# A change to a kernel

A Trainium2 kernel in raw Bass. Each change is traced through the code before it is run; then its result is given, and at the end why.

## The inputs

From the reference program:

~~~python
kernel_name = 'mk_gnn_resnorm_d2_gnn_r8_86a6dd'
~~~

The reference program's inputs, by name, type and shape:

~~~text
x: float32 [6250, 48]
src: int32 [200000]
dst: int32 [200000]
edge_attr_40: float32 [200000, 40]
edge_weight: float32 [200000]
node_type_119: int32 [6250]
node_vec: float32 [6250]
L1_gnn_W1: float32 [48, 40]
L1_gnn_b1: float32 [48]
L1_gnn_W2: float32 [48, 48]
L1_gnn_b2: float32 [48]
L1_gnn_emb: float32 [119, 32]
L1_gnn_adaptW: float32 [32, 32]
L1_gnn_gamma: float32 [48]
L1_gnn_beta: float32 [48]
~~~

## The kernel

This version passes the check below. Parts that the changes do not touch are left out, as marked.

~~~python
from contextlib import ExitStack, contextmanager
from math import pi
import concourse.bass as bass
from concourse import mybir
F32 = mybir.dt.float32
BF16 = mybir.dt.bfloat16
U8 = mybir.dt.uint8
F8 = mybir.dt.float8e4
F16 = mybir.dt.float16
I32 = mybir.dt.int32
U32 = mybir.dt.uint32
ALU = mybir.AluOpType
ACT = mybir.ActivationFunctionType
AX = mybir.AxisListType.X
P = 128
# ... lines 16 to 28 left out
def gnn(nc, x, src, dst, edge_attr, edge_weight, node_type, node_vec, W1, b1, W2, b2, emb, adaptW, gamma, beta, out):
    N, H = x.shape
    E, R = edge_attr.shape
    G = emb.shape[1]
    NB = -(-N // P)
    LAST = N - (NB - 1) * P
    NP = NB * P
    SP_ = 125
    SPW = 112
    assert 0 < SPW < SP_ - 1
    ST = E // SP_
    assert SP_ * ST == E
    WD = H + 1 + G
    with ExitStack() as ctx:
        def sb(name, shape, dt=F32, c=ctx):
            return c.enter_context(nc.sbuf_tensor(name, shape, dt))
        def ps(name, shape, dt=F32, c=ctx):
            return c.enter_context(nc.psum_tensor(name, shape, dt))
# ... lines 47 to 53 left out
        def own_semaphores():
            before = nc.snapshot_sems()
            yield
            nc.all_engine_barrier()
            nc.clear_and_free_semaphores(nc.allocated_since(before))
# ... lines 59 to 68 left out
        GR = 2
        GB = P // GR
# ... lines 71 to 76 left out
        KG = NB * GR
# ... lines 78 to 92 left out
        assert SH * AL == P and ER * P - E <= HALO
# ... lines 94 to 96 left out
        assert AGAIN * WT == NWIN * WE - E and 0 <= AGAIN < P and WE <= E < NWIN * WE + 1
        assert 2 * W0 == ND and FILLED < W0
        assert ND % DG == 0 and DROP * HOME > SLOTS and QC * P == ND * GB and ND // 5 * 5 == ND and E % AL == 0 and ST % AL == 0
# ... lines 100 to 111 left out
        mult = sb("mult", [P, NB])
# ... lines 113 to 139 left out
        ones_w = sb("ones_w", [P, P], BF16)
# ... lines 141 to 152 left out
        def setup(edges_in, first_memsets):
# ... lines 154 to 156 left out
            with nc.Block() as block, ExitStack() as c:
                tp = ps("tp", [P, 512], c=c)
# ... lines 159 to 168 left out
                def _(dve):
# ... lines 170 to 180 left out
                    nc.vector.memset(ones_w[:, :], 1.0)
# ... lines 182 to 223 left out
        def adapted(block, c, emb_n, dst_n):
            eT = sb("eT", [G, 4 * P], c=c)
            pt = ps("pt", [G, 512], c=c)
            pq = ps("pq", [P, 512], c=c)
# ... lines 228 to 250 left out
            def copies(act):
                for n, (a, b) in enumerate(lots):
# ... lines 253 to 255 left out
                    nc.scalar.activation(eT[:, 0:(b - a) * P], pt[:, 0:(b - a) * P], ACT.Copy).then_inc(s_eTc, 1)
                    act.wait_ge(s_q, n + 1)
                    nc.scalar.activation(dst_n[:, a:b, H + 1:WD], pq[:, 0:(b - a) * G].rearrange("p (s g) -> p s g", g=G), ACT.Copy).then_inc(s_qc, 1)
# ... lines 259 to 277 left out
        def index_edges(pair_k, pair_b, zero, win, io_k, dst_sb, src_sb, ew, et, zt, s_edges, s_zt, s_zd, s_degT):
            with ExitStack() as c:
# ... lines 280 to 285 left out
                assert KP * 4 == NR and NT <= P and NG * 5 == PAIRS and QC >= 2 * KP // 2
# ... lines 287 to 294 left out
                ohhi = pair_b[0:SP_, :, :].rearrange("p n t -> p (n t)")[:, 0:NR * HI].rearrange("p (k h) -> p k h", h=HI)
                above = sb("i_above", [P, P], F32, c)
                cnt = sb("cnt", [P, QC], F32, c)
                upto = sb("i_upto", [P, QC], F32, c)
                bound_i = sb("bound_i", [P, QC], I32, c)
                bound = sb("bound", [P, QC], F32, c)
                at_f = sb("at_f", [P, QC], F32, c)
                at_u = sb("at_u", [P, QC], U32, c)
                at_i = sb("at_i", [P, 3, QC], I32, c)
                type_i = sb("i_typei", [P, 1], I32, c)
                type_f = sb("i_typef", [P, 1], F32, c)
                ohz = sb("i_ohz", [NT, 2, ZW], BF16, c)
                etT = sb("i_etT", [G, NT], F32, c)
                tab = sb("i_tab", [NT, 3, 2, G], BF16, c)
                f_i = sb("f_i", [P, QG, P], I32, c)
                lane = sb("lane", [P, QG, P], BF16, c)
                dl = sb("dl", [P, QG, P], F32, c)
                is_d = sb("is_d", [P, 2, QG, P], BF16, c)
                off = sb("off", [P, QG, P], F32, c)
                combo = sb("combo", [P, QG, P], BF16, c)
                degp = sb("degp", [P, QC, GR], F32, c)
                bad = sb("bad", [P, 3], F32, c)
# ... lines 317 to 323 stand in the diff
                s_eT, s_eTc, s_q, s_tab = sem("i_eT"), sem("i_eTc"), sem("i_q"), sem("i_tab")
                s_ohz, s_pz, s_pzc = sem("i_ohz"), sem("i_pz"), sem("i_pzc")
                s_st, s_key, s_cwr = sem("i_st"), sem("i_key"), sem("i_cwr")
                s_edge, s_at = sem("i_edge"), sem("i_at")
                s_near = [sem(f"i_near{g}") for g in range(NG)]
                s_ch, s_pair, s_tr, s_deg = sem("i_ch"), sem("i_pair"), sem("i_tr"), sem("i_deg")
                s_cp = [sem("i_cpb"), sem("i_cpk")]
                s_bad, s_badT = sem("i_bad"), sem("i_badT")
                s_z = sem("i_z")
                nodes_of = lambda n: range(2 * n, min(2 * n + 2, NB))
                with nc.Block() as block:
                    def copies(act):
                        for g in range(NG):
                            cols = slice(g * QG * P, (g + 1) * QG * P)
                            act.wait_ge(s_tr, g + 1)
                            for n, to in enumerate((pair_b, pair_k)):
                                nc.scalar.activation(to[:, cols, :], pP[:, n, 0:QG * P].unsqueeze(2).to_broadcast([P, QG * P, 2]),
                                                     ACT.Copy).then_inc(s_cp[n], 1)
                            for n in range(5 * g, 5 * g + 5):
                                act.wait_ge(s_pz, n + 1)
                                m = len(nodes_of(n))
                                got = pZ[:, n % 2, 0:m * 6 * G].rearrange("p (b t e g) -> p b t e g", t=3, e=2, g=G)
                                nc.scalar.activation(embp[:, 2 * n:2 * n + m, :, :], got[:, :, :, 0, :], ACT.Copy)
                                nc.scalar.activation(qp[:, 2 * n:2 * n + m, :, :], got[:, :, :, 1, :], ACT.Copy).then_inc(s_pzc, 1)
# ... lines 348 to 358 left out
                    def _(sp):
# ... lines 360 to 372 left out
                        with nc.allow_non_contiguous_dma(reason="a word per node"):
                            sp.dma_start(degT.rearrange("(c l d) -> l c d", l=P, d=GR), degp[:, :, :]).then_inc(s_degT, 16)
                        sp.wait_ge(s_st, 32)
                    @block.gpsimd
                    def _(pool):
                        nc.gpsimd.iota(io_i[:, :], pattern=[[1, P]], base=0, channel_multiplier=0).then_inc(s_io, 1)
                        nc.gpsimd.iota(type_i[:, :], pattern=[[0, 1]], base=0, channel_multiplier=1).then_inc(s_io, 1)
                        nc.gpsimd.iota(bound_i[:, :], pattern=[[GR * P, QC]], base=0, channel_multiplier=GR).then_inc(s_io, 1)
# ... lines 381 to 390 left out
                    def _(pe):
                        win.pe_start(pe)
                        for q in range(4):
                            pe.wait_ge(s_lo, q + 1)
                            for k in range(KP):
                                m = nc.tensor.matmul(pC[:, 0:QC], ohlo[:, q % 2, k, :], ohhi[:, q * KP + k, 0:QC],
# ... lines 397 to 399 left out
                        nc.tensor.matmul(pC[:, 64:64 + QC], above[:, :], cnt[:, :], start=True, stop=False)
                        nc.tensor.matmul(pC[:, 64:64 + QC], ones[:, :], upto[:, :], start=False, stop=True).then_inc(s_sum, 1)
                        pe.wait_ge(s_et, 16)
                        nc.tensor.transpose(pQ[0:G, 0:NT], et[:, 0, :], ident[0:NT, 0:NT]).then_inc(s_eT, 1)
                        pe.wait_ge(s_eTc, 1)
                        nc.tensor.matmul(pQ[0:NT, P:P + G], etT[:, :], awT[:, :]).then_inc(s_q, 1)
                        pe.wait_ge(s_tab, 1)
                        for g in range(NG):
# ... lines 408 to 415 left out
                            for n in range(5 * g, 5 * g + 5):
# ... lines 417 to 419 left out
                                for b in nodes_of(n):
                                    at = b * P - g * ZW
                                    m = nc.tensor.matmul(pZ[:, n % 2, (b % 2) * 6 * G:(b % 2 + 1) * 6 * G], ohz[:, g % 2, at:at + P],
# ... lines 423 to 427 left out
                    def _(dve):
# ... lines 429 to 446 left out
                        nc.vector.tensor_tensor(ohhi[:, :, :].rearrange("p k (a t) -> p k a t", t=2), twos(HI, NR),
                                                a2[:, 1, :, :].unsqueeze(2).to_broadcast([SP_, NR, HI // 2, 2]), ALU.is_equal)
                        for q in range(4):
                            if q >= 2:
                                dve.wait_ge(s_lof, q - 1)
                            nc.vector.tensor_tensor(ohlo[:, q % 2, :, :].rearrange("p k (a t) -> p k a t", t=2), twos(P, KP),
                                                    a2[:, 0, q * KP:(q + 1) * KP, :].unsqueeze(2).to_broadcast([SP_, KP, P // 2, 2]),
                                                    ALU.is_equal).then_inc(s_lo, 1)
                        dve.wait_ge(s_lof, 4)
                        nc.vector.tensor_copy(cnt[:, :], pC[:, 0:QC])
# ... lines 457 to 462 left out
                        nc.vector.tensor_scalar(at_f[:, :], pC[:, 64:64 + QC], -1.0, 0.0, ALU.add, ALU.max)
# ... lines 464 to 476 left out
                        nc.vector.tensor_copy(etT[:, :], pQ[0:G, 0:NT]).then_inc(s_eTc, 1)
                        def types(q):
# ... lines 479 to 484 left out
                            nc.vector.tensor_scalar(ohz[:, q % 2, 0:b - a], zt[:, q % 2, 0:b - a], type_f[0:NT, :], None, ALU.is_equal)
# ... lines 486 to 488 left out
                        nc.vector.tensor_copy(et[:, 1, :], pQ[0:NT, P:P + G])
# ... lines 490 to 501 left out
                        for g in range(NG):
# ... lines 503 to 509 left out
                            for d in range(GR):
                                step(nc.vector.tensor_scalar(is_d[:, d, :, :], dl[:, :, :], float(d), None, ALU.is_equal))
# ... lines 512 to 514 left out
                            for d in range(GR):
# ... lines 516 to 529 left out
        def edge_windows(c):
            CT = 8
            chunks = [(a, min(a + CT, WT)) for a in range(0, WT, CT)]
            pairs_of = lambda q: (chunks[q][1] - chunks[q][0]) // 2
            assert WT % CT == 0 and len(chunks) % 2 == 0
# ... lines 535 to 539 left out
            attrT = sb("w_attrT", [2 * R, CT // 2, P], F32, c)
            hid = sb("w_hid", [2 * H + 1, CT // 2, P], F32, c)
# ... lines 542 to 545 left out
            diag = sb("w_diag", [P, P], BF16, c)
            before = sb("w_before", [P, P], BF16, c)
            label = sb("w_label", [P, 1], F32, c)
# ... lines 549 to 552 left out
            off_b = sb("w_offb", [P, NB], BF16, c)
            ahead = sb("w_ahead", [P, 1], F32, c)
            meta = sb("w_meta", [P, WT, 3], F32, c)
            inv = sb("w_inv", [P, WT], F32, c)
            sx = sb("w_sx", [P, WT], F32, c)
            sxb = sb("w_sxb", [P, WT], BF16, c)
            dcol = sb("w_dcol", [P, 1], F32, c)
            home = sb("w_home", [P, WT], F32, c)
            rcol = sb("w_rcol", [P, 1], F32, c)
            io_s = sb("w_ios", [P, NB, WT], BF16, c)
            cont = sb("w_cont", [P, NB, WT], BF16, c)
            go_on = sb("w_goon", [P, WT], BF16, c)
            oh = sb("w_oh", [P, NB, WT], BF16, c)
            run = sb("w_run", [P, NB, WT], BF16, c)
            tot = sb("w_tot", [P, NB], BF16, c)
            to_here = sb("w_tohere", [P, P], BF16, c)
            rk = sb("w_rk", [P, NB, WT], BF16, c)
            rank = sb("w_rank", [P, WT], F32, c)
            rmax = sb("w_rmax", [P, 1], F32, c)
            pos = sb("w_pos", [P, WT], F32, c)
            slot = sb("w_slot", [P, WT], U32, c)
            pay = sb("w_pay", [P, WT, PW], F32, c)
# ... lines 575 to 581 stand in the diff
            s_pay, s_free = sem("w_pay"), sem("w_free")
            s_sc = [sem(f"w_sc{q}") for q in range(MC)]
            s_diag, s_lab, s_tot, s_off, s_offb, s_ch = sem("w_diag"), sem("w_lab"), sem("w_tot"), sem("w_off"), sem("w_offb"), sem("w_ch")
            s_pe, s_pool, s_sp = sem("w_pe"), sem("w_pool"), sem("w_sp")
            last_n = chunks[-1][1] - chunks[-1][0]
            def load_keys(sp, w):
                at = sp.value_load(block_at[0:1, bass.ds(w, 1)], min_val=0, max_val=E - WE)
                sp.wait_ge(s_kf, w + 1)
                sp.sem_inc(s_sp, 1)
                sp.dma_start(kwin[:, :], keyT[bass.ds(at, WE)].rearrange("(p j) -> p j", p=P)).then_inc(s_win, 16)
                sp.dma_start(cwin[:, :], cwT[bass.ds(at, WE)].rearrange("(p j) -> p j", p=P)).then_inc(s_win, 16)
                return at
            def load_attr(sp, w, at):
                sp.wait_ge(s_T, w * MC + MC)
                sp.sem_inc(s_sp, 1)
                sp.dma_start(attr[:, :, :], edge_attr[bass.ds(at, WE), :].rearrange("(p j) f -> p j f", p=P)).then_inc(s_attr, 16)
            def pool_start(pool):
                pool.wait_ge(s_init, 1)
                for n in range(last_n):
                    pool.dma_start(seed[n * P:(n + 1) * P, :], ones[:, 0:4]).then_inc(s_sc[MC - 1], 16)
                pool.wait_ge(s_sc[MC - 1], 16 * last_n)
                pool.sem_inc(s_free, MC - 1)
# ... lines 604 to 617 left out
                    if q or not released:
                        release(pool, w, q)
            def pool_end(pool):
                pool.wait_ge(s_sc[MC - 1], 16 * last_n * (NWIN + 1))
            def pe_start(pe):
                pe.sem_inc(s_T, MC)
                pe.sem_inc(s_h, 1)
                pe.sem_inc(s_g, 1)
            def transposes(pe, w, q):
                if q == 0:
                    pe.wait_ge(s_attr, w * 16 + 16)
                    pe.sem_inc(s_pe, 1)
                pe.wait_ge(s_aT, w * MC + q + 1)
                pe.sem_inc(s_pe, 1)
                for i in range(pairs_of(q)):
                    t = chunks[q][0] + 2 * i
                    x_ = nc.tensor.transpose(pT[0:2 * R, i * P:(i + 1) * P], attr[:, t:t + 2, :].rearrange("p t f -> p (t f)"), ident[:, :])
                x_.then_inc(s_T, 1)
            def hidden(pe, w, q):
                n = pairs_of(q)
                pe.wait_ge(s_aT, w * MC + q + 2)
                pe.wait_ge(s_hid, w * MC + q + 1)
# ... lines 640 to 668 stand in the diff
                                     ones[0:2 * H + 1, 0:1].to_broadcast([2 * H + 1, CT // 2 * P]), ACT.Copy).then_inc(s_hid, 1)
                act.wait_ge(s_hid, 1)
                act.sem_inc(s_aT, 1)
            def act_parts(act, w, n):
                if 1 <= n < MC + 1:
                    q = n - 1
                    m = pairs_of(q)
                    act.wait_ge(s_h, w * MC + q + 2)
                    act.wait_ge(s_g, w * MC + q + 1)
                    nc.scalar.activation(hid[0:2 * H, 0:m, :].rearrange("h t e -> h (t e)"), pH[0:2 * H, 0:m * P],
                                         ACT.Silu, bias=b1c2[:, :]).then_inc(s_hid, 1)
                if n < MC:
                    m = pairs_of(n)
                    act.wait_ge(s_T, w * MC + n + 1 + MC)
                    act.wait_ge(s_h, w * MC + n + 1)
                    nc.scalar.activation(attrT[:, 0:m, :].rearrange("r t e -> r (t e)"), pT[0:2 * R, 0:m * P],
                                         ACT.Copy).then_inc(s_aT, 1)
            def dve_start(dve):
                nc.vector.memset(pay[:, :, :], 0.0)
                nc.vector.memset(slot[:, :], 0)
                nc.vector.memset(go_on[:, :], 0.0)
# ... lines 690 to 694 left out
                nc.vector.tensor_scalar(to_here[:, :], above_b[:, :], last_p[:, :], None, ALU.add)
# ... lines 696 to 702 left out
            def fields(dve, w):
# ... lines 704 to 714 left out
                step(nc.vector.tensor_scalar(diag[:, :], ident_b[:, :], d_f[:, 0:1], None, ALU.mult))
                dve.sem_inc(s_diag, 1)
                nc.vector.tensor_tensor(label[:, :], held[:, :], d_f[:, WT - 1:WT], ALU.subtract)
                nc.vector.tensor_scalar(sx[:, :], f_i[:, 0, :], rcol[:, :], None, ALU.add)
                nc.vector.tensor_scalar(f_i[:, 4, :], f_i[:, 4, :], 16, None, ALU.logical_shift_right)
                nc.vector.tensor_tensor(go_on[:, 1:WT], d_f[:, 1:WT], d_f[:, 0:WT - 1], ALU.is_equal)
                nc.vector.tensor_scalar(same[:, :], d_f[:, :], d_f[:, 0:1], None, ALU.is_equal)
                step(nc.vector.tensor_tensor(ahead[:, :], d_f[:, WT - 1:WT], dcol[:, :], ALU.subtract))
                nc.vector.scalar_tensor_tensor(label[:, :], label[:, :], last_p[:, :], d_f[:, WT - 1:WT], ALU.mult, ALU.add)
                nc.vector.tensor_scalar(meta[:, :, 1:3], f_i[:, 2:4, :].rearrange("p c t -> p t c"), 1.0, None, ALU.add)
                nc.vector.tensor_copy(sxb[:, :], sx[:, :])
                nc.vector.scalar_tensor_tensor(base_e[:, :], f_i[:, 4, :], float(NB * DG * P - DG), d_f[:, :], ALU.mult, ALU.add)
                nc.vector.tensor_scalar(home[:, :], sx[:, :], HOME, -float(DG), ALU.mult, ALU.add)
                nc.vector.tensor_scalar(dcol[:, :], dcol[:, :], 1.0, None, ALU.add)
                nc.vector.tensor_tensor(dtop[:, :], dtop[:, :], ahead[:, :], ALU.max)
                step(nc.vector.tensor_copy(cont[:, :, :], go_on[:, :].unsqueeze(1).to_broadcast([P, NB, WT])))
                nc.vector.tensor_copy(held[:, :], d_f[:, WT - 1:WT])
                nc.vector.tensor_tensor(whole[:, :], d_f[:, 0:1], d_f[:, WT - 1:WT], ALU.is_equal)
                nc.vector.tensor_tensor(home[:, :], home[:, :], base_e[:, :], ALU.add)
                step(nc.vector.tensor_tensor(oh[:, :, :], io_s[:, :, :], sxb[:, :].unsqueeze(1).to_broadcast([P, NB, WT]), ALU.is_equal))
                assert step.n == 6
            def counts(dve, w):
                step = window_chain(dve, w, 6)
# ... lines 738 to 744 stand in the diff
                assert step.n == 9
            def ranks(dve, w, part):
                step = window_chain(dve, w, {1: 9, 2: 10, 3: 13}[part])
                if part == 1:
                    dve.wait_ge(s_offb, w + 1)
                    nc.vector.scalar_tensor_tensor(carry[:, :], off_b[:, :], whole[:, :], run[:, :, WT - 1], ALU.mult, ALU.add)
                    step(nc.vector.tensor_tensor(rk[:, :, :], off_b[:, :].unsqueeze(2).to_broadcast([P, NB, WT]),
                                                 same[:, :].unsqueeze(1).to_broadcast([P, NB, WT]), ALU.mult))
                if part == 2:
                    step(nc.vector.tensor_tensor(rk[:, :, :], rk[:, :, :], run[:, :, :], ALU.add))
                    step(nc.vector.tensor_tensor(rk[:, :, :], rk[:, :, :], oh[:, :, :], ALU.mult))
                    step(nc.vector.tensor_reduce(rank[:, :], rk[:, :, :].rearrange("p s j -> p j s"), AX, ALU.add))
                if part == 3:
                    nc.vector.tensor_reduce(rmax[:, :], rank[:, :], AX, ALU.max)
                    step(nc.vector.scalar_tensor_tensor(pos[:, :], rank[:, :], float(DG), home[:, :], ALU.mult, ALU.add))
                    step(nc.vector.tensor_tensor(rtop[:, :], rtop[:, :], rmax[:, :], ALU.max))
                    assert step.n == 15
            def rows_out(dve, w, q):
                a, b = chunks[q]
                step = window_chain(dve, w, 15 + q)
                dve.wait_ge(s_g, w * MC + q + 2)
                dve.wait_ge(s_free, w * MC + q + 1)
                nc.vector.tensor_copy(pay[:, a:b, H:PW], meta[:, a:b, :])
                nc.vector.tensor_copy(slot[:, a:b], pos[:, a:b])
                step(nc.vector.tensor_tensor(pay[:, a:b, 0:H], pG[:, q % 2, 0:(b - a) * H].rearrange("p (t f) -> p t f", f=H),
                                             meta[:, a:b, 0].unsqueeze(2).to_broadcast([P, b - a, H]), ALU.mult))
                dve.sem_inc(s_pay, 1)
            win = Windows()
# ... lines 773 to 779 stand in the diff
            win.act_start, win.act_parts = act_start, act_parts
            win.dve_start, win.fields, win.counts, win.ranks, win.rows_out = dve_start, fields, counts, ranks, rows_out
            return win
        def adjacency(win, pair_k, pair_b, zero, io_k, s_zd, s_degT):
            NBAT = 8
            PT = GB // NBAT
            OB = 8
            with ExitStack() as c:
                ohb = sb("ohb", [P, OB, PT, P], BF16, c)
                ohk = sb("ohk", [P, OB, PT, KG], BF16, c)
# ... lines 790 to 796 stand in the diff
                s_st = [sem("a_st0"), sem("a_st1")]
                with nc.Block() as block:
                    MARKS = 2 * NBAT
                    @block.sync
                    def _(sp):
                        at_zd = 16 * DG
                        with sp.Fori(0, FILLED) as w:
                            at_w = win.load_keys(sp, w)
                            win.load_attr(sp, w, at_w)
                            sp.wait_ge(s_zd, w * 32 + at_zd)
                            sp.sem_inc(s_clear, 1)
                            for n in range(2):
                                sp.dma_start(stretch(2 * w + DG + n), zero[:, :].unsqueeze(1)).then_inc(s_zd, 16)
                        sp.wait_ge(s_zd, 16 * (DG + 2 * FILLED))
                        sp.wait_ge(s_degT, 16)
                        node_in(sp, x_sb, x, s_node)
                        sp.dma_start(gb[:, 0, :], gamma.rearrange("(o n) -> o n", o=1).to_broadcast([P, H])).then_inc(s_node, 16)
                        sp.dma_start(gb[:, 1, :], beta.rearrange("(o n) -> o n", o=1).to_broadcast([P, H])).then_inc(s_node, 16)
                        with nc.allow_non_contiguous_dma(reason="a word per node"):
                            node_in(sp, mult.rearrange("p (b o) -> p b o", o=1), node_vec.rearrange("(n o) -> n o", o=1), s_node)
                            node_in(sp, z_sb.rearrange("p (b o) -> p b o", o=1), node_type.rearrange("(n o) -> n o", o=1), s_node)
                            sp.dma_start(deg[:, :], degT.rearrange("(b p) -> p b", p=P)).then_inc(s_degT, 16)
# ... lines 819 to 823 left out
                        sp.wait_ge(s_node, 16 * 8)
                    @block.gpsimd
                    def _(pool):
                        with pool.Fori(0, W0 - 1) as w:
                            pool.wait_ge(s_clear, w + 1)
                            def in_single(t):
                                pool.wait_ge(s_turn, w * MARKS + (10 + t * MARKS // WT))
                                pool.sem_inc(s_poolgo, 1)
                            win.scatter(pool, w, in_single)
                        win.release(pool, W0 - 1, 0)
                    @block.vector
                    def _(dve):
                        twos = lambda n: io_k[:, 0:n].rearrange("p (a t) -> p a t", t=2).unsqueeze(1).to_broadcast([P, PT, n // 2, 2])
                        def one_hots(D, b):
                            at = bass.ds(D * GB + b * PT, PT)
                            dve.wait_ge(s_grp, D * (2 * NBAT) + 2 * b + 2)
                            nc.vector.tensor_tensor(ohb[:, b % OB, :, :].rearrange("p q (a t) -> p q a t", t=2), twos(P),
                                                    pair_b[:, at, :].unsqueeze(2).to_broadcast([P, PT, P // 2, 2]), ALU.is_equal)
                            last = nc.vector.tensor_tensor(ohk[:, b % OB, :, :].rearrange("p q (a t) -> p q a t", t=2), twos(KG),
                                                           pair_k[:, at, :].unsqueeze(2).to_broadcast([P, PT, KG // 2, 2]), ALU.is_equal)
                            last.then_inc(s_oh, 1)
                        nc.vector.memset(seen[:, :], 0)
                        nc.vector.memset(words(1), 0)
                        nc.vector.drain().then_inc(s_or, 1)
                        def look(D, u):
                            dve.wait_ge(s_ev, D * (2 * NBAT) + 2)
                            dve.wait_ge(s_or, D + 1)
                            nc.vector.tensor_tensor(seen[:, :], seen[:, :], words(u), ALU.bitwise_or).then_inc(s_or, 1)
                        with dve.Fori(0, W0) as w:
                            for turn in range(MARKS):
                                one_hots(2 * w + turn // NBAT, turn % NBAT)
                                if turn == 0:
                                    win.fields(dve, w)
                                if turn == 3:
                                    win.counts(dve, w)
                                if 8 <= turn < 11:
                                    win.ranks(dve, w, turn - 7)
                                if 11 <= turn < 15:
                                    win.rows_out(dve, w, turn - 11)
                                if turn % NBAT == NBAT - 1:
                                    look(2 * w + turn // NBAT, 1 - turn // NBAT)
                        look(ND, 1)
                        n = NB * P // 4
                        dve.wait_ge(s_or, ND + 2)
                        while n % 2 == 0:
                            n //= 2
                            nc.vector.tensor_tensor(seen[:, 0:n], seen[:, 0:n], seen[:, n:2 * n], ALU.bitwise_or)
                            nc.vector.drain()
                        nc.vector.tensor_scalar(seen[:, 0:n], seen[:, 0:n], 4, HIGH_NIBBLES, ALU.logical_shift_right, ALU.bitwise_and)
                        nc.vector.drain()
                        nc.vector.tensor_reduce(many[:, :], seen[:, 0:n], AX, ALU.max)
                    @block.tensor
                    def _(pe):
                        pe.sem_inc(s_grp, 2 * OB)
                        def batch(D, b):
                            pe.wait_ge(s_oh, D * NBAT + b + 1)
                            pe.sem_inc(s_turn, 1)
                            for g in range(2):
# ... lines 882 to 888 stand in the diff
                            for turn in range(MARKS):
                                batch(2 * w + turn // NBAT, turn % NBAT)
                                if turn % 2 and turn // 2 < win.turns:
                                    win.pe_parts(pe, w, turn // 2)
                                if turn == 0:
                                    win.labels(pe, w)
                                if turn == 4:
                                    win.offsets(pe, w)
                        pe.sem_inc(s_turn, 2 * MARKS)
                    @block.scalar
# ... lines 899 to 905 stand in the diff
                                if n == 0:
# ... lines 907 to 916 stand in the diff
                            for u in range(2):
                                def parts(b):
                                    turn = u * NBAT + b
                                    if turn % 2 and turn // 2 < win.turns:
                                        win.act_parts(act, w, turn // 2)
                                    if turn == 4:
                                        win.act_offsets(act, w)
                                block_out(2 * w + u, u, w, parts)
                        for u in range(2):
                            act.wait_ge(s_st[u], 16 * (ND // 2 + 1))
        def split(dve, parts, rest, step):
            step(nc.vector.tensor_scalar(parts[0], rest, 1.0, None, ALU.mult))
            step(nc.vector.tensor_tensor(rest, rest, parts[0], ALU.subtract))
            step(nc.vector.tensor_scalar(parts[1], rest, 1.0, None, ALU.mult))
            step(nc.vector.tensor_tensor(parts[2], rest, parts[1], ALU.subtract))
        def layer_norm_parts(name, t, tmp):
            s_var, s_std = sem(name + "_var"), sem(name + "_std")
            wide = lambda a: a[:, :].unsqueeze(2).to_broadcast([P, NB, H])
            def vector(dve):
                nc.vector.tensor_reduce(s1[:, :], t, AX, ALU.add)
                nc.vector.drain()
# ... lines 938 to 953 left out
        def propagate(win, h_all):
            MD = 5
            NM = ND // MD
            assert NM * STEPS // 2 == PROP + 1 and NM % 2 == 0
            halves = [(0, 3), (3, 5)]
            H3 = 3 * H
            with ExitStack() as c:
# ... lines 961 to 970 left out
                pL = ps("pL", [P, 2, 512], c=c)
# ... lines 972 to 983 left out
                def iterations(eng, body, before=None, after=None):
# ... lines 985 to 988 left out
                    with eng.Fori(0, STEPS - 1) as k:
                        if before:
                            before(k)
# ... lines 992 to 995 left out
                    if before:
                        before(STEPS - 1)
# ... lines 998 to 1000 left out
                with nc.Block() as block:
                    @block.sync
                    def _(sp):
                        def body(it, D, v, w):
                            for q in range(MD):
                                sp.wait_ge(s_pz, it * MD + q + 1)
                                sp.sem_inc(s_spgo, 1)
                                sp.dma_start(adj[:, q, :], adjT[bass.ds(D + q, 1), :, :].rearrange("o p f -> p (o f)")).then_inc(s_A[q], 16)
# ... lines 1009 to 1020 left out
                        win.pool_end(pool)
                    @block.tensor
                    def _(pe):
                        pe.sem_inc(s_pz, MD)
                        def before(k):
                            pe.wait_ge(s_gp, k + 1)
                            pe.sem_inc(s_gone, 1)
                        def body(it, D, v, w):
                            piece = 0
                            for q in range(MD):
                                half = 0 if q < halves[0][1] else 1
                                o = q - halves[half][0]
                                pe.wait_ge(s_A[q], it * 16 + 16)
                                if o == 0:
                                    pe.wait_ge(s_upd[half], it + 1)
                                for a, b in cuts:
                                    pe.sem_inc(s_turn, 1)
                                    for n in range(a, b):
                                        x_ = nc.tensor.matmul(pL[:, half, o * H3:(o + 1) * H3], counts_of(q, n),
                                                              parts[:, n, :, :].rearrange("p t f -> p (t f)"), start=n == 0, stop=n == NB - 1)
                                    if b == NB:
                                        x_.then_inc(s_pz, 1)
# ... lines 1043 to 1049 stand in the diff
                                        win.offsets(pe, w)
                                    piece += 1
                        iterations(pe, body, before=before)
                    @block.scalar
                    def _(act):
                        act.wait_ge(s_dv, 1)
                        nc.scalar.activation(root[:, :], root[:, :], ACT.Sqrt).then_inc(s_ds, 1)
                        with act.Fori(W0, NWIN) as w:
                            for turn in range(win.turns):
                                win.act_parts(act, w, turn)
                                if turn == 2:
                                    win.act_offsets(act, w)
                    @block.vector
                    def _(dve):
                        nc.vector.tensor_scalar(root[:, :], deg[:, :], 1.0, None, ALU.add).then_inc(s_dv, 1)
                        nc.vector.memset(g_all[:, ND - 1, :], 0.0)
                        dve.wait_ge(s_ds, 1)
                        nc.vector.reciprocal(dinv[:, :], root[:, :])
                        nc.vector.drain()
                        nc.vector.tensor_scalar(dinv02[:, :], dinv[:, :], 1.0 - ALPHA, None, ALU.mult)
                        nc.vector.tensor_tensor(g_all[:, 0:NB, :], x_sb[:, :, :], wide(dinv[:, 0:NB], NB), ALU.mult)
                        nc.vector.drain()
# ... lines 1072 to 1077 left out
                        def update(it, D, step, half):
                            a, b = halves[half]
                            n = b - a
                            at = bass.ds(D + a, n)
# ... lines 1082 to 1090 left out
                        def body(it, D, v, w):
                            step = Chain(dve, s_ch, it * NCH)
                            if w is None:
                                update(it, D, step, 0)
                            elif v == 0:
# ... lines 1096 to 1100 left out
                                update(it, D, step, 0)
                                win.rows_out(dve, w, 1)
                            else:
                                win.rows_out(dve, w, 2)
                                update(it, D, step, 0)
                                win.rows_out(dve, w, 3)
                            update(it, D, step, 1)
                            assert step.n == NCH
# ... lines 1109 to 1113 left out
        def convolve(agg, dst_h, h_all, spare):
            with ExitStack() as c:
# ... lines 1116 to 1123 left out
                assert CUT[-1] == NB and NB % UN == 1
# ... lines 1125 to 1148 left out
                pG = ps("cG", [P, 3, 2, 512], c=c)
                pE = ps("cE", [P, 512], c=c)
                pO = ps("cO", [P, 512], c=c)
                banks = lambda a: a.rearrange("p (b j) w -> p b j w", b=2)
                g_of = lambda k: pG[:, k % 3, :, 0:QB * WD].rearrange("p b (j w) -> p b j w", w=WD)
                g_at = lambda k, j: pG[:, k % 3, j // QB, j % QB * WD:(j % QB + 1) * WD]
# ... lines 1155 to 1182 left out
                with nc.Block() as block:
# ... lines 1184 to 1236 left out
                    def _(dve):
                        dr = lambda i: nc.vector.drain()
                        def take_ends(S, u, first, turn):
                            dve.wait_ge(s_rows[u], turn * (16 * (ND // DG)) + 16 * (ND // DG))
# ... lines 1241 to 1261 left out
                        def spread(k, S_of):
# ... lines 1263 to 1265 left out
                            nc.vector.tensor_scalar(ohT[:, k % 2, 0:2 * n, :].rearrange("p m e -> p (m e)"), lanes[:, c_, 0:2 * n * P], idx[:, :], None,
                                                    ALU.is_equal).then_inc(s_ohT, 1)
# ... lines 1268 to 1270 left out
                        def sources(it, k, i):
# ... lines 1272 to 1275 left out
                            nc.vector.tensor_tensor(ohs[:, c_, 0:n, :].rearrange("p j (a t) -> p j a t", t=2), twos.unsqueeze(1).to_broadcast([P, n, P // 2, 2]),
                                                    sl2[:, u, CUT[c_]:CUT[c_ + 1], :].unsqueeze(2).to_broadcast([P, n, P // 2, 2]), ALU.is_equal).then_inc(s_oh, 1)
# ... lines 1278 to 1320 left out
                    def _(act):
                        nc.scalar.activation(tabp[:, :, :, W1c:WD], qp[:, :, :, :], ACT.Copy).then_inc(s_rdy, 1)
                        def load_cur(S, u):
                            nc.scalar.activation(cur[:, u, :, :], embp[:, bass.ds(S, 1), :, :].rearrange("p o t g -> p (o t) g"), ACT.Copy).then_inc(s_cur, 1)
                        def copy_lanes(S, first):
# ... lines 1326 to 1328 left out
                            nc.scalar.activation(lanesT[:, :], pLT[0:2 * NB, :], ACT.Copy).then_inc(s_LTc, 1)
# ... lines 1330 to 1342 left out
                        def body(it, k, i, last):
# ... lines 1344 to 1351 left out
                            nc.scalar.activation(es[:, k % 2, 0:w_es], pE[:, 0:w_es], ACT.Copy).then_inc(s_es, 1)
# ... lines 1353 to 1453 left out
        def order_flags(c):
            row = sb("o_row", [1, 4], F32, c)
            pT = ps("o_pT", [P, 512], c=c)
            s_tr = sem("o_tr")
            def beside(block, c_):
                @block.tensor
                def _(pe):
                    nc.tensor.transpose(pT[0:1, 0:P], rtop[:, :], ident[:, :]).then_inc(s_tr, 1)
                    nc.tensor.transpose(pT[0:1, P:2 * P], dtop[:, :], ident[:, :]).then_inc(s_tr, 1)
                    nc.tensor.transpose(pT[0:1, 2 * P:3 * P], many[:, :], ident[:, :]).then_inc(s_tr, 1)
            def behind(dve):
                dve.wait_ge(s_tr, 3)
                nc.vector.tensor_reduce(row[:, 3:4], pT[0:1, 2 * P:3 * P], AX, ALU.max)
                nc.vector.tensor_reduce(row[:, 0:1], pT[0:1, 0:P], AX, ALU.max)
                nc.vector.tensor_reduce(row[:, 2:3], pT[0:1, P:2 * P], AX, ALU.max)
# ... lines 1469 to 1556 left out
        def general_path():
            with ExitStack() as c:
# ... lines 1559 to 1566 left out
                diag, eq, dup = sb_("diag", [SP_, SP_]), sb_("eq", [SP_, SP_]), sb_("dup", [SP_, SP_])
# ... lines 1568 to 1570 left out
                pk, psum_rows, pa, ph, pg = (ps(n, [P, 512], F32, c) for n in ("pk", "psum_rows", "pa", "ph", "pg"))
# ... lines 1572 to 1578 left out
                def add_pass(name, table, W, key, other, messages):
# ... lines 1580 to 1593 left out
                    with nc.Block() as block:
# ... lines 1595 to 1614 left out
                        def _(dve):
                            with dve.Fori(0, ST) as t:
# ... lines 1617 to 1622 left out
                                step(nc.vector.tensor_scalar(diag[:, :], ident[0:SP_, 0:SP_], kf[:, :], None, ALU.mult))
                                dve.sem_inc(s_eq, 1)
                                dve.wait_ge(s_kt, t + 1)
                                step(nc.vector.tensor_scalar(eq[:, :], pk[0:SP_, 0:SP_], kf[:, :], None, ALU.is_equal))
# ... lines 1627 to 1643 left out
                                assert step.n == NV
                        @block.tensor
                        def _(pe):
                            with pe.Fori(0, ST) as t:
# ... lines 1648 to 1658 left out
                                nc.tensor.matmul(pk[0:SP_, 0:SP_], ones[0:SP_, 0:SP_], diag[:, :]).then_inc(s_kt, 1)
                                pe.wait_ge(s_msg, t + 1)
                                nc.tensor.matmul(psum_rows[0:SP_, 0:W], eq[:, :], rows[:, 0:W]).then_inc(s_sum, 1)
                        if messages:
# ... lines 1663 to 1669 left out
                            def _(act):
                                nc.scalar.activation(hid[:, :], ones[0:H + 1, 0:SP_], ACT.Copy).then_inc(s_hc, 1)
                                act.wait_ge(s_hc, 1)
                                with act.Fori(0, ST) as t:
                                    act.wait_ge(s_aT, t + 1)
                                    nc.scalar.activation(attrT[:, :], pa[0:R, 0:SP_], ACT.Copy).then_inc(s_aTc, 1)
# ... lines 1676 to 1756 left out
~~~

## The check

Each version is built for the chip and then run in the instruction-level simulator with its race detector on. The run must end, and the outputs must be finite and agree with the reference within bounds. A version can fail by a data race, a semaphore race, a deadlock, NaN or inf, wrong values, a read of memory that it has not written, or a refusal by the build. The simulator fills memory that was never written with NaN and refuses most reads of bytes that still belong to an earlier tile.

## Change 1, to the kernel above

~~~diff
--- before.py
+++ after.py
@@ -317,7 +317,8 @@
                 pair = ew
                 bad_row = ps("bad_row", [1, 512], c=c)
                 pP = ps("pP", [P, 2, 1024], BF16, c)
-                pC, pZ, pQ = win.pR, win.pG, win.pT
+                pC = ps("pC", [P, 512], c=c)
+                pZ, pQ = win.pG, win.pT
                 s_dst, s_src, s_ew, s_et = s_edges
                 s_io = sem("i_io")
                 s_lo, s_lof, s_cnt, s_pre, s_sum = sem("i_lo"), sem("i_lof"), sem("i_cnt"), sem("i_pre"), sem("i_sum")
@@ -575,7 +576,10 @@
             pT = ps("w_pT", [P, 512], c=c)
             pH = ps("w_pH", [P, 512], c=c)
             pG = ps("w_pG", [P, 2, 512], c=c)
-            pR = ps("w_pR", [P, 512], c=c)
+            GATES = CT // 2 * 2 * H
+            assert GATES + P <= 512 and GATES + NB <= 512
+            offs = pG[:, 0, GATES:GATES + NB]
+            labs = pG[:, 1, GATES:GATES + P]
             seed = dram("seed", [CT * P, 4])
             s_init, s_kf, s_win, s_attr = sem("w_init"), sem("w_kf"), sem("w_win"), sem("w_attr")
             s_T, s_aT, s_h, s_hid, s_g = sem("w_T"), sem("w_aT"), sem("w_h"), sem("w_hid"), sem("w_g")
@@ -640,29 +644,31 @@
                 pe.sem_inc(s_pe, 1)
                 nc.tensor.matmul(pH[0:2 * H, 0:n * P], w1T2[:, :],
                                  attrT[:, 0:n, :].rearrange("r t e -> r (t e)")).then_inc(s_h, 1)
-            def gates(pe, w, q):
+            def gates(pe, w, q, offsets_first):
                 pe.wait_ge(s_hid, w * MC + q + 2)
                 pe.wait_ge(s_pay, w * MC + q + 1)
                 pe.sem_inc(s_pe, 1)
+                if q == 0 and offsets_first:
+                    pe.wait_ge(s_offb, w + 1)
                 for i in range(pairs_of(q)):
                     x_ = nc.tensor.matmul(pG[:, q % 2, i * 2 * H:(i + 1) * 2 * H], hid[:, i, :], w2T2[:, :])
                 x_.then_inc(s_g, 1)
-            def pe_parts(pe, w, n):
+            def pe_parts(pe, w, n, offsets_first=True):
                 if 2 <= n < MC + 2:
-                    gates(pe, w, n - 2)
+                    gates(pe, w, n - 2, offsets_first)
                 if 1 <= n < MC + 1:
                     hidden(pe, w, n - 1)
                 if n < MC:
                     transposes(pe, w, n)
             def labels(pe, w):
                 pe.wait_ge(s_diag, w + 1)
-                nc.tensor.matmul(pR[:, P:2 * P], ones_w[:, :], diag[:, :]).then_inc(s_lab, 1)
+                nc.tensor.matmul(labs, ones_w[:, :], diag[:, :]).then_inc(s_lab, 1)
             def offsets(pe, w):
                 pe.wait_ge(s_tot, w + 1)
-                nc.tensor.matmul(pR[:, 0:NB], before[:, :], tot[:, :]).then_inc(s_off, 1)
+                nc.tensor.matmul(offs, before[:, :], tot[:, :]).then_inc(s_off, 1)
             def act_offsets(act, w):
                 act.wait_ge(s_off, w + 1)
-                nc.scalar.activation(off_b[:, :], pR[:, 0:NB], ACT.Copy).then_inc(s_offb, 1)
+                nc.scalar.activation(off_b[:, :], offs, ACT.Copy).then_inc(s_offb, 1)
             def act_start(act):
                 act.wait_ge(s_init, 1)
                 nc.scalar.activation(hid[:, :, :].rearrange("h t e -> h (t e)"),
@@ -738,7 +744,7 @@
                 flat = lambda a: a[:, :, :].rearrange("p s j -> p (s j)")
                 step(nc.vector.tensor_tensor_scan(flat(run), flat(cont), flat(oh), 0.0, ALU.mult, ALU.add))
                 dve.wait_ge(s_lab, w + 1)
-                nc.vector.scalar_tensor_tensor(before[:, :], pR[:, P:2 * P], label[:, :], to_here[:, :], ALU.is_equal, ALU.mult)
+                nc.vector.scalar_tensor_tensor(before[:, :], labs, label[:, :], to_here[:, :], ALU.is_equal, ALU.mult)
                 step(nc.vector.tensor_tensor(firsts[:, :], carry[:, :], run[:, :, WT - 1], ALU.subtract))
                 step(nc.vector.scalar_tensor_tensor(tot[:, :], firsts[:, :], last_p[:, :], run[:, :, WT - 1], ALU.mult, ALU.add))
                 dve.sem_inc(s_tot, 1)
@@ -773,7 +779,7 @@
             win.turns, win.chunks = MC + 2, MC
             win.io_s, win.rtop, win.dtop, win.pT = io_s, rtop, dtop, pT
             win.labels, win.act_offsets = labels, act_offsets
-            win.pG, win.pR = pG, pR
+            win.pG = pG
             win.load_keys, win.load_attr = load_keys, load_attr
             win.pool_start, win.scatter, win.release, win.pool_end = pool_start, scatter, release, pool_end
             win.pe_start, win.pe_parts, win.offsets = pe_start, pe_parts, offsets
@@ -790,7 +796,8 @@
                 adj = sb("adj", [P, 2, NB, P], U8, c)
                 words = lambda u: adj[:, u, :, :].rearrange("p s d -> p (s d)").bitcast(I32)
                 seen = sb("a_seen", [P, NB * P // 4], I32, c)
-                pA = ps("pA", [P, 2, 512], c=c)
+                BANKS = 4
+                pA = ps("pA", [P, BANKS, 512], c=c)
                 s_clear, s_turn, s_poolgo = sem("a_clear"), sem("a_turn"), sem("a_poolgo")
                 s_node, s_or = sem("a_node"), sem("a_or")
                 s_oh, s_grp, s_ev = sem("a_oh"), sem("a_grp"), sem("a_ev")
@@ -882,7 +889,7 @@
                                 n = 2 * b + g
                                 pe.wait_ge(s_ev, D * (2 * NBAT) + n + 1)
                                 for j in range(PT // 2):
-                                    m = nc.tensor.matmul(pA[:, n % 2, j * KG:(j + 1) * KG], ohb[:, b % OB, g * (PT // 2) + j, :],
+                                    m = nc.tensor.matmul(pA[:, n % BANKS, j * KG:(j + 1) * KG], ohb[:, b % OB, g * (PT // 2) + j, :],
                                                          ohk[:, b % OB, g * (PT // 2) + j, :])
                                 m.then_inc(s_grp, 1)
                         with pe.Fori(0, W0) as w:
@@ -899,7 +906,7 @@
                     def _(act):
                         for u in range(2):
                             act.dma_start(adjT[u, :, 0:P], zero[:, 0:P // 2].bitcast(BF16)).then_inc(s_st[u], 16)
-                        act.sem_inc(s_ev, 2)
+                        act.sem_inc(s_ev, BANKS)
                         def block_out(D, u, it, parts):
                             for n in range(2 * NBAT):
                                 act.wait_ge(s_grp, D * (2 * NBAT) + n + 1 + 2 * OB)
@@ -907,10 +914,10 @@
                                     act.wait_ge(s_st[u], it * 16 + 16)
                                     act.wait_ge(s_or, D + 1)
                                 nc.scalar.activation(adj[:, u, :, n * PT:(n + 1) * PT].rearrange("p s (j d) -> p s j d", d=GR),
-                                                     pA[:, n % 2, 0:PT // 2 * KG].rearrange("p (j s d) -> p s j d", s=NB, d=GR), ACT.Copy).then_inc(s_ev, 1)
+                                                     pA[:, n % BANKS, 0:PT // 2 * KG].rearrange("p (j s d) -> p s j d", s=NB, d=GR), ACT.Copy).then_inc(s_ev, 1)
                                 if n % 2:
                                     parts(n // 2)
-                            act.wait_ge(s_ev, D * (2 * NBAT) + 2 * NBAT + 2)
+                            act.wait_ge(s_ev, D * (2 * NBAT) + 2 * NBAT + BANKS)
                             act.dma_start(adjT[bass.ds(D, 1), :, :].rearrange("o p f -> p (o f)"),
                                           adj[:, u, :, :].rearrange("p s d -> p (s d)").bitcast(BF16)).then_inc(s_st[u], 16)
                         with act.Fori(0, W0) as w:
@@ -1043,7 +1050,7 @@
                                     if w is not None and piece % 5 == 0 and piece // 5 < TURNS0:
                                         turn = piece // 5 + v * TURNS0
                                         if turn < win.turns:
-                                            win.pe_parts(pe, w, turn)
+                                            win.pe_parts(pe, w, turn, False)
                                     if w is not None and v == 0 and piece == 3:
                                         win.labels(pe, w)
                                     if w is not None and v == 0 and piece == 10:
~~~

### Trace

1. The hunks, in order.
 - index_edges: `pC` stops being `win.pR` and becomes its own PSUM tensor `[P, 512]` fp32, one bank. `pZ, pQ` still come from `win.pG, win.pT`.
 - edge_windows: `pR` is dropped. `offs` is `pG` bank 0, columns `GATES:GATES+NB`; `labs` is `pG` bank 1, columns `GATES:GATES+P`.
 - `gates` and `pe_parts` gain `offsets_first`, with a wait on `s_offb` at q == 0. `labels`, `offsets` and `act_offsets` use the new views.
 - `counts` reads `labs`.
 - `win.pR` is no longer exported.
 - adjacency: `pA` goes from 2 banks to `BANKS = 4`.
 - The PE matmul indexes `n % BANKS`.
 - ACT's seed of `s_ev` goes from 2 to 4, the eviction reads `n % BANKS`, and the wait before the store becomes `+ BANKS`.
 - propagate: `pe_parts(..., False)`.

2. PSUM space. The windows now hold `pT` 1 + `pH` 1 + `pG` 2 = 4 banks. index_edges adds `bad_row` 1, `pP` 2 (2 x 1024 bf16 = 4096 B) and `pC` 1, making 8, the same as before (5 + 3). adjacency makes 4 + 4 = 8. The Trainium skill's PSUM page gives 8 banks of 2 KiB per partition, so it fits exactly. The earlier 8 in index_edges leaves no room for another tensor held across both. In propagate the windows hold one bank fewer.

3. Shapes of the views. Gates write `pairs_of(q) * 2H`, at most 4 * 2H = 8H columns, and `GATES = CT // 2 * 2 * H = 8H`. So `offs` and `labs` start just past them, and the assert keeps both inside 512 columns. A one-shot matmul with first_mm clears written-bits over the bank, not data (the Trainium skill, PSUM). Nothing here accumulates across matmuls, so neighbouring values survive.

4. Does `labels(w)` write bank 1 while DVE still reads it for window w-1? It waits `s_diag >= w+1`, raised by `fields(w)`, which comes in DVE order after `rows_out(w-1, 3)`, whose last read is wrapped in `step` before `s_pay` is raised. The line `pe.wait_ge(s_diag, w + 1)` closes it.

5. Does `gates(w, 1)` write bank 1 while `counts(w)` reads `labs`, or `gates(w, 0)` write bank 0 while ACT reads `offs`? In adjacency `gates(w, 0)` waits `s_offb >= w+1`. That follows ACT's read of `offs`, which follows `s_off`, then `s_tot`, raised after DVE's read of `labs`. `gates(w, 1)` is later on PE. Ordered.

6. Can that new wait hang? PE calls `pe_parts` at odd turns: n = 0, 1, 2 at turns 1, 3, 5; `offsets` is at turn 4. ACT calls `act_offsets` in `parts(4)` after evicting groups 8 and 9, which PE filled in turn 4. DVE's `counts` is at turn 3, and its `s_lab` comes from PE turn 0. None needs PE turn 5, so no cycle.

7. propagate, flag False. `labels` is at piece 3, `gates(w, 0)` at piece 10 and `offsets` right after it at piece 10. Gates q = 0 come before `offsets` on PE, so waiting there would hang; hence False. `rows_out(w, 0)` follows `ranks`, which waits `s_offb`, so its read of bank 0 is after the `offsets` write. `gates(w, 1)` is behind `offsets`, which waited `s_tot`, so `labs` has been read. `gates(w, 2)` reuses bank 0; the initial count of `s_pay` is in left-out lines, but with two buffers it needs `rows_out(w, 0)`, which is after `s_offb`. Closed on that reading.

8. The PE side of `pA`. The group with running index k = D*16 + n waits `s_ev >= k + 1`. With seed 4 that means k - 3 evictions, numbers 0 to k-4, so the last user of bank k % 4 is gone (16 is a multiple of 4, so `n % BANKS` continues across D). k = 0 to 3 pass at once; k = 4 needs 5, i.e. eviction 0. Right. ACT's store waits D*16 + 16 + 4, i.e. all 16 evictions of block D. Right.

9. Every other wait on `s_ev`. `look` reads `dve.wait_ge(s_ev, D * (2 * NBAT) + 2)` and has no hunk. With seed 2 the value D*16 + 2 meant D*16 evictions: every group of block D-1 in `adj`. With seed 4 it means D*16 - 2: groups 14 and 15 of block D-1 may be missing. Yet `look` then reads `words(u)`, the whole of `adj[:, u, :, :]`, for block D-1 (D = 2w, u = 1; D = 2w+1, u = 0).

10. Does something else order those two evictions before the read?
 - `one_hots(D, 7)` waits `s_grp >= D*16 + 16`; with PE's seed 2 * OB = 16 that is D*16 groups filled by PE, not evicted by ACT.
 - `counts` at turn 3 waits `s_lab`; `labels` follows batch (2w, 0), whose second group waited `s_ev >= D*16 + 2`, again D*16 - 2 evictions.
 - `s_or` is raised by DVE itself.
 So for D = 2w at turn 7 with w >= 1, evictions D*16-2 and D*16-1 are unordered with DVE's read.

11. Odd D, turn 15: `rows_out` with q = 3 at turn 14 waits `s_g` from gates at PE turn 11, after batch (2w+1, 3), whose group 7 waits `s_ev >= D*16 + 8`, i.e. D*16 + 4 evictions. That covers block D-1, so the odd calls are safe by luck.

12. The last call, `look(ND, 1)`, waits ND*16 + 2, so ND*16 - 2 evictions suffice. Groups 14 and 15 of block ND-1, written by ACT at `adj[:, 1, :, 14*PT:16*PT]`, still have no edge to DVE's read. The preceding `s_g` edge reaches only (ND-1)*16 + 4. Here the read can start as eviction 13 completes, with two ACT writes left.

13. Is it a count race or a hang instead? `s_ev` is raised by ACT alone, so the wait is met by one producer's increments. The threshold is low, so nothing blocks. The kind is an unordered SBUF write (ACT) against a read (DVE).

14. Weighing. The moves into `pG` hold, the space fits and PE/ACT rotate four banks correctly. The seed change breaks the one consumer of `s_ev` left with its constant 2: `look` reads `adj` two evictions early. The missing edge exists on every schedule, at D = 2 first and again at ND, so the race detector should report it before values matter; a wrong OR into `seen` would be only secondary. The forecast is a data race on `adj`.

Verdict before the run: it fails with a data race (chance of passing: 4 in 100).

### Result

The version failed with a data race.

~~~text
RaceCondition: Single-core race (core 0)
READ(adj) without proper synchronization with prior op WRITE(adj) which is Activation instruction #126, but this READ is only synchronized with Activation instructions through #125.
Prior Instruction I-2365 : ACT Activation wait:S[a_grp]>=R[Activation_tmp_2362] out=[dt.uint8@adj_set+6384:[[12544, 128], [128, 49], [1, 8]]] in=[dt.float32@pA_set+1024:[[2048, 128], [2, 49], [98, 4], [1, 2]], 0, 1, 0] func=ActivationFunctionType.Copy  update:S[a_ev]++1
Current Instruction I-1538 : DVE TensorTensor wait:S[a_or]>=R[DVE_tmp_1535] out=[dt.int32@a_seen_set:[[1568, 128], [1, 1568]]] in=[dt.int32@a_seen_set:[[1568, 128], [1, 1568]], dt.int32@adj_set+1568:[[3136, 128], [1, 1568]]] op=AluOpType.bitwise_or  update:S[a_or]++1
~~~

## Trying a fix

Steps 9 and 10 found it. `adj_set+6384` is u = 1, `n` = 14; bank 2 at `pA_set+1024` agrees. DVE's I-1538 reads `words(1)`, synchronized through #125, not #126. The wait in `look` must carry the new seed, `BANKS`; lowering ACT's seed would undo the four-bank rotation.

~~~diff
--- before.py
+++ after.py
@@ -854,5 +854,5 @@
                         nc.vector.drain().then_inc(s_or, 1)
                         def look(D, u):
-                            dve.wait_ge(s_ev, D * (2 * NBAT) + 2)
+                            dve.wait_ge(s_ev, D * (2 * NBAT) + BANKS)
                             dve.wait_ge(s_or, D + 1)
                             nc.vector.tensor_tensor(seen[:, :], seen[:, :], words(u), ALU.bitwise_or).then_inc(s_or, 1)
~~~

With seed 4, the patched wait means D * 16 real evictions, so all of block D - 1 is in `adj` before the OR, in the loop and in `look(ND, 1)`. Those evictions need no DVE work beyond block D - 1 and its window parts, so no cycle arises, and no memory is added. The remaining risk is a fault that the race hid, in the shared `pG` banks or in a left-out wait on `s_ev`; the printed order of both looks sound. Chance of passing: 90 in 100.

The patched version passed the check.

The run confirms that the wait in `look` was the fault; the patched version was not run on a chip. The patch cures it: the read again follows D * 16 evictions, as before the change. It gives up no printed part of the change and asks for no more order than the read needs. The printed code shows no other place to mend. The pass was for all hunks together; none was tested alone.

## Why change 1 failed

The rule comes from the code: where a wait for at least a count is the only order between a read and its producer, it must ask for the semaphore's seed plus the increments that the read needs. With seed 2, `+ 2` asked for D * 16 evictions, and this protected the read in the passing kernel. A chip would be exposed too: the Trainium skill's architecture page calls unsynchronised access by independent engines a real hazard. `seen` could miss two groups' bytes; no run showed that harm.

The trace in hindsight. Step 9 decided it with its count of D*16 - 2 evictions, and step 10 holds in finding no other edge at even D; the message agrees with both. Step 12's second place, `look(ND, 1)`, has the same arithmetic; the message does not report it, and the patched version cures it by the same line. Step 7 rested on left-out lines, the initial count of `s_pay` and the order of `ranks` in propagate; step 10 also passes over the left-out part of `fields`. The pass of the patched version settles the `pG` sharing and the eight-bank space for the simulator.

To carry over. When a buffer rotation grows and its semaphore's seed grows with it, recount every wait on that semaphore, including consumers on other engines that hold the old seed as a bare constant.
